# A change to a kernel

A Trainium2 kernel in raw Bass. Each change is traced through the code before it is run; then its result is given, and at the end why.

## The inputs

From the reference program:

~~~python
kernel_name = 'mk_conv_seq_d1_conv_nchw128_3d322e'
~~~

The reference program's inputs, by name, type and shape:

~~~text
x: float32 [32, 128, 56, 56]
L0_conv_w1: float32 [128, 128, 3, 3]
L0_conv_alpha1: float32 [1]
L0_conv_gamma1: float32 [128]
L0_conv_beta1: float32 [128]
L0_conv_w2: float32 [128, 128, 3, 3]
L0_conv_alpha2: float32 [1]
L0_conv_gamma2: float32 [128]
L0_conv_beta2: float32 [128]
~~~

## The kernel

This version passes the check below. Parts that the changes do not touch are left out, as marked.

~~~python
from contextlib import ExitStack
import concourse.bass as bass
import numpy as np
from concourse import mybir
F32 = mybir.dt.float32
F32R = mybir.dt.float32r
BF16 = mybir.dt.bfloat16
ALU = mybir.AluOpType
ACT = mybir.ActivationFunctionType
BN_EPS = 1e-5
Q_MIN, Q_MAX = -4.0, 3.0
ROUND = 12582912.0
SCALE = 24.0
SLOTS = 10
XBUFS = 6
def residual_block(nc, x, w1, alpha1, gamma1, beta1, w2, alpha2, gamma2, beta2, out):
    IMAGES, C, H, W = x.shape
    TAPS = w1.shape[2] * w1.shape[3]
    PIX = H * W
    TILES = 9
    WINO = 4 * TILES
    N = TILES * W
    CHUNKS = [(36, 43), (43, 50), (50, 56)]
    NC = len(CHUNKS)
    PITCH = W + 1
    LEAD = 1
    M = 6
    PAIRS = M // 2
    M_BANK = range(M)
    CHUNK_BANK = [6, 7, 6]
# ... lines 31 to 43 stand in the diff
    STEPS = 2 * IMAGES
    AHEAD = 3
    OWN_LOTS = SLOTS // XBUFS
    DRAM_LOT = -(-SLOTS // XBUFS)
    LOTS = IMAGES // XBUFS
    PADS = 2 * 4 + 2
    LSQ_G = float(np.float32(1.0) / np.sqrt(np.float32(float(C * C * TAPS) * Q_MAX)))
    assert C == 128 and CHUNKS[0][0] == WINO and CHUNKS[-1][1] == H and SLOTS % 2 == 0 and SPILL % 2 == 0
    xi = x.rearrange("b c h w -> b c (h w)")
    oi = out.rearrange("b c h w -> b c (h w)")
    y1_dram = nc.dram_tensor("conv1_spill", (SPILL, C, PIX), F32, kind="Internal").ap()
    y2_dram = nc.dram_tensor("conv2_spill", (SPILL, C, PIX), F32, kind="Internal").ap()
    with ExitStack() as ctx:
        def sb(name, shape, dt):
            return ctx.enter_context(nc.sbuf_tensor(name, shape, dt))
        def sem(name):
            return ctx.enter_context(nc.semaphore(name))
        slots = sb("slots", [C, SLOTS, W + PIX], F32)
        AT = [0, PIX, 2 * PIX, 3 * PIX, 4 * PIX, 5 * PIX]
        TEMPS = 5 * PIX + 2 * ((D_PLANE + 7) // 8 * 8)
        size = TEMPS + 4 * N
        assert WEIGHTS * C <= PIX and 6 * TILES * W <= PIX and V_PLANE <= PIX and size >= XBUFS * PIX
        base = (nc.sbuf_base + 31) // 32 * 32
        sb("plane_arena", [C, size], F32)
        def placed(name, n, dt, start):
            return nc.alloc_sbuf_tensor_at(name, [C, n], dt, offset=base + start * 4)
        w1T = nc.alloc_sbuf_tensor_at("w1T", [C, WEIGHTS, C], F32R, offset=base + AT[0] * 4)
        wT = [w1T, sb("w2T", [C, WEIGHTS, C], F32R)]
        q_rows = placed("q_rows", 4 * N, F32, AT[1])
        p_rows = placed("p_rows", 2 * N, F32, AT[1] + 4 * N)
        v_rows = placed("v_rows", M * N, F32, AT[2])
        v_plane = [placed(f"v_{part}", V_PLANE, F32R, AT[3 + k]) for k, part in enumerate(("hi", "lo"))]
        d_plane = [placed(f"d_{part}", D_PLANE, F32R, AT[5] + k * ((D_PLANE + 7) // 8 * 8))
                   for k, part in enumerate(("hi", "lo"))]
        m1, m3, d1, s1 = (placed(name, N, F32, TEMPS + k * N) for k, name in enumerate(("m1", "m3", "d1", "s1")))
        xbuf = [placed(f"xbuf{b}", PIX, F32, b * PIX) for b in range(XBUFS)]
        ident = sb("ident", [C, C], BF16)
        alpha_in = sb("alpha_in", [C, 2], F32)
        gb = sb("gamma_beta", [C, 4], F32)
        alpha = sb("alpha_s", [C, 2], F32)
        alpha_squared = sb("alpha_squared", [C, 2], F32)
        tiny = sb("tiny", [C, 16], F32)
        minus_half = sb("minus_half", [C, 1], F32)
        affine = sb("affine", [C, 2, 2], F32)
        squares = sb("squares", [C, (H - WINO) * W], BF16)
        sums = [sb(f"sums{b}", [C, COLS], F32) for b in range(2)]
        totals = sb("totals", [C, 2, COLS], F32)
        minus_shift = sb("minus_shift", [C, 2], F32)
        psum = ctx.enter_context(nc.psum_tensor("conv_psum", [C, 8, 512], F32))
        w_raw = [slots[:, SLOTS - 1, W + k * C * TAPS:W + (k + 1) * C * TAPS] for k in range(2)]
        w_int = [slots[:, SLOTS - 2, W + k * C * SUMS // 2:W + (k + 1) * C * SUMS // 2].bitcast(BF16)
# ... lines 95 to 98 left out
        x0_top_landed = sem("x0_top_landed")
        x0_rest_landed = sem("x0_rest_landed")
# ... lines 101 to 107 left out
        w_int_ready = [sem("w1_int_ready"), sem("w2_int_ready")]
        transposed = sem("transposed")
        wT_ready = sem("wT_ready")
        x_landed = [sem(f"x_landed{b}") for b in range(2)]
# ... lines 112 to 116 left out
        hi_ready = sem("hi_ready")
        lo_ready = sem("lo_ready")
        pool_lo_ready = sem("pool_lo_ready")
        relu_ready = sem("relu_ready")
        m_done = sem("m_done")
        m_copied = sem("m_copied")
        sums_ready = sem("sums_ready")
        rows_ready = sem("rows_ready")
        chunk_done = sem("chunk_done")
        evac_done = sem("evac_done")
        squared = sem("squared")
        totalled = sem("totalled")
# ... lines 129 to 137 left out
        HI = PAIRS + 1
        LO = 2
        PLO = 2
        SR = 6
        RR = 4
        def slot(p, r0=0, r1=H):
            a, b = (r0 + 1) * W, (r1 + 1) * W
            if isinstance(p, int):
                return slots[:, p % SLOTS, a:b]
# ... lines 147 to 152 stand in the diff
        def dram_image(t, i):
            if isinstance(i, int):
                return t[i]
            return t[bass.ds(i, 1)].rearrange("b c n -> c (b n)")
        def rows_of(ap):
            return ap.rearrange("c (r w) -> c r w", w=W)
        def window(plane, r0, r1):
            at = LEAD + r0 * PITCH
            return plane[:, at:at + (r1 - r0) * PITCH].rearrange("c (r w) -> c r w", w=PITCH)[:, :, 0:W]
        def run_length(rows):
            return (rows * PITCH - 1 + 1) // 2 * 2
        def run(plane, r0, r1, shift):
            at = LEAD + r0 * PITCH + shift
            return plane[:, at:at + run_length(r1 - r0)]
        def bank_run(bank, rows):
            return psum[:, bank, 0:run_length(rows)]
        def bank_rows(bank, rows):
            at = bank * 512 - min(bank, 1)
            flat = psum.rearrange("c b n -> c (b n)")[:, at:at + rows * PITCH]
            col = min(bank, 1)
            return flat.rearrange("c (r w) -> c r w", w=PITCH)[:, :, col:col + W]
        def pair_window(half, k):
# ... lines 175 to 184 stand in the diff
            return nc.vector.tensor_scalar(w_raw[k], w_raw[k], Q_MIN, ROUND, ALU.max, ALU.add)
        def integer_taps(k):
            return nc.vector.tensor_scalar(w_int[k][:, 0:TAPS * C].rearrange("o (t c) -> o c t", t=TAPS),
                                           w_raw[k].rearrange("o (c t) -> o c t", t=TAPS),
                                           ROUND, None, ALU.subtract)
        def sum_taps(k, link):
            g0, g1, g2 = (w_int[k][:, kh * 3 * C:(kh + 1) * 3 * C] for kh in range(3))
            a, b, c, d = (w_int[k][:, (TAPS + 3 * j) * C:(TAPS + 3 * j + 3) * C] for j in range(4))
            def stt(out, in0, scalar, in1):
                return nc.vector.scalar_tensor_tensor(out=out, in0=in0, scalar=scalar, in1=in1,
                                                      op0=ALU.mult, op1=ALU.add)
            link(stt(b, g2, 1.0, g0))
            link(stt(d, g2, 4.0, g0))
            link(stt(a, g1, 1.0, b))
            link(stt(b, g1, -1.0, b))
            link(stt(c, g1, 2.0, d))
            stt(d, g1, -2.0, d).then_inc(w_int_ready[k], 1)
        def in_lots(engine, first_lot, image):
# ... lines 203 to 206 left out
            for q in range(OWN_LOTS * XBUFS, DRAM_LOT * XBUFS):
                image(q, q // XBUFS, q % XBUFS, q >= SLOTS)
# ... lines 209 to 211 left out
            for q in range(LOTS * XBUFS, IMAGES):
# ... lines 213 to 215 left out
        def _(sp):
            def squared_through(g):
                sp.wait_ge(squared, g * NSQ + NSQ)
            for k, a in enumerate((alpha1, alpha2)):
# ... lines 220 to 237 stand in the diff
                sp.dma_start(slot(m), dram_image(xi, m)).then_inc(x_landed[b], 16)
            def phase1_store(k, b, lot):
                squared_through(k)
                if not (isinstance(lot, int) and lot == 0):
                    sp.wait_ge(y1_stored[b], lot * 16)
                sp.dma_start(dram_image(y1_dram, k), slot(k)).then_inc(y1_stored[b], 16)
            FIRST = SLOTS - AHEAD
# ... lines 245 to 247 left out
            with sp.Fori(0, (SPILL - FIRST) // 2) as i:
                for e in range(2):
                    phase1_load(i * 2 + (SLOTS + e), e, i * 2 + e, i)
                    phase1_store(i * 2 + (FIRST + e), (FIRST + e) % 2, i + (FIRST + e) // 2)
            for k in range(FIRST + (SPILL - FIRST) // 2 * 2, IMAGES - AHEAD):
                phase1_load(k + AHEAD, (k + AHEAD) % 2, k + AHEAD - SLOTS, (k + AHEAD - SLOTS) // 2)
                if k < SPILL:
                    phase1_store(k, k % 2, k // 2)
            for b in range(2):
                sp.wait_ge(y1_stored[b], 16 * (SPILL // 2))
            def phase2_load(m, b, old, lot):
                sp.wait_ge(relu_ready, (m - 2) * NR + NR)
                squared_through(old + IMAGES)
                sp.wait_ge(y2_stored[b], lot * 16 + 16)
                sp.dma_start(slot(m + SPILL), dram_image(y1_dram, old)).then_inc(y1_landed[b], 16)
            def phase2_store(k, b, lot):
                squared_through(k + IMAGES)
                if not (isinstance(lot, int) and lot == 0):
                    sp.wait_ge(y2_stored[b], lot * 16)
                sp.dma_start(dram_image(y2_dram, k), slot(k + SPILL)).then_inc(y2_stored[b], 16)
            for k in range(FIRST):
                phase2_store(k, k % 2, k // 2)
            with sp.Fori(0, (SPILL - FIRST) // 2) as i:
                for e in range(2):
                    phase2_load(i * 2 + (SLOTS + e), e, i * 2 + e, i)
                    phase2_store(i * 2 + (FIRST + e), (FIRST + e) % 2, i + (FIRST + e) // 2)
            for k in range(FIRST + (SPILL - FIRST) // 2 * 2, IMAGES - AHEAD):
                phase2_load(k + AHEAD, (k + AHEAD) % 2, k + AHEAD - SLOTS, (k + AHEAD - SLOTS) // 2)
                if k < SPILL:
                    phase2_store(k, k % 2, k // 2)
            def load_residual(q, b):
                sp.dma_start(xbuf[b][:, :], dram_image(xi, (q + 2 * SPILL) % IMAGES)).then_inc(res_landed[b], 16)
# ... lines 280 to 299 stand in the diff
                sp.wait_ge(added, q + (1 - XBUFS))
                load_residual(q, b)
                if spilled:
                    load_y2(q, i, b)
            in_lots(sp, 1, phase3_load)
            for b in range(XBUFS):
                sp.wait_ge(out_stored[b], 16 * len(range(b, IMAGES, XBUFS)))
        @block.gpsimd
        def _(pool):
            nc.gpsimd.memset(minus_half[:, :], -0.5).then_inc(half_ready, 1)
            nc.gpsimd.memset(ident[:, :], 0.0).then_inc(ident_zeroed, 1)
            pool.wait_ge(ident_zeroed, 1)
            nc.gpsimd.affine_select(out=ident[:, :], in_=ident[:, :], compare_op=ALU.not_equal, fill=1.0, base=0,
                                    pattern=[[-1, C]], channel_multiplier=1).then_inc(ident_ready, 1)
            for plane in (*v_plane, *d_plane):
                nc.gpsimd.memset(plane[:, 0:LEAD].bitcast(F32), 0.0).then_inc(pads_ready, 1)
                rows = (plane.shape[1] - LEAD) // PITCH
                nc.gpsimd.memset(plane[:, LEAD:LEAD + rows * PITCH].rearrange("c (r w) -> c r w", w=PITCH)
                                 [:, :, W:PITCH].bitcast(F32), 0.0).then_inc(pads_ready, 1)
            for plane in d_plane:
# ... lines 320 to 326 stand in the diff
            for k in range(2):
                with pool.Fori(k * IMAGES, (k + 1) * IMAGES) as g:
                    lo_of_pairs(g)
                pool.wait_ge(var_ready, k + 1)
                nc.gpsimd.tensor_tensor(tiny[:, 1:2], tiny[:, 0:1], minus_half[:, :], ALU.pow).then_inc(powed, 1)
        @block.scalar
# ... lines 333 to 355 stand in the diff
                    nc.scalar.copy(pair_window(0, k), pair_rows(k)).then_inc(hi_ready, 1)
            def hi_direct(g, p):
                if not (isinstance(g, int) and g == 0):
                    act.wait_ge(chunk_done, g * NC)
                nc.scalar.copy(window(d_plane[0], 0, D_ROWS),
                               rows_of(slot(p + SLOTS, WINO - 1))).then_inc(hi_ready, 1)
            def take_m(g, j):
                if not (isinstance(g, int) and g == 0):
                    act.wait_ge(sums_ready, g * SR + (2 * j + 2 - SR))
                act.wait_ge(m_done, g * M + (2 * j + 1))
                nc.scalar.copy(rows_of((m1, m3)[j][:, :]), bank_rows(M_BANK[2 * j], TILES)).then_inc(m_copied, 1)
            def take_chunk(g, p, b, j):
                r0, r1 = CHUNKS[j]
                col = 4 + j
                act.wait_ge(chunk_done, g * NC + (j + 1))
# ... lines 371 to 395 stand in the diff
                if not first:
                    square(g - 1, p + (SLOTS - 1), 1 - b, phase, 0)
                take_m(g, 1)
                if not first:
                    square(g - 1, p + (SLOTS - 1), 1 - b, phase, 1)
# ... lines 401 to 427 stand in the diff
                def relu_next():
                    if landed is not None:
# ... lines 430 to 444 stand in the diff
                for b in range(2):
                    phase2(i * 2 + b, b)
            with act.Fori((SLOTS - 2) // 2, (IMAGES - 2) // 2) as i:
                for b in range(2):
                    phase2(i * 2 + b, b, landed=i - ((SLOTS - 2) // 2 - 1))
            phase2(IMAGES - 2, 0)
            phase2(IMAGES - 1, 1, last=True)
            finish_phase(STEPS - 1, SPILL + IMAGES - 1, 1, 1)
            act.wait_ge(affine_ready, 2)
            def finish(q, i, b, spilled):
                act.wait_ge(added, q + 1)
                z = slot(q + 2 * SPILL)
# ... lines 457 to 460 left out
                act.dma_start(dram_image(oi, (q + 2 * SPILL) % IMAGES), z).then_inc(out_stored[b], 16)
# ... lines 462 to 465 left out
        def _(dve):
            steps = [0]
            def link(ins):
                steps[0] += 1
                ins.then_inc(dve_step, 1)
                dve.wait_ge(dve_step, steps[0])
            nc.vector.memset(slots[:, :, 0:W], 0.0).then_inc(zeros_ready, 1)
            nc.vector.memset(totals[:, :, :], 0.0).then_inc(zeros_ready, 1)
            dve.wait_ge(alpha_landed, 2 * 16)
            link(nc.vector.tensor_scalar(tiny[:, 4:6], alpha_in[:, :], LSQ_G, None, ALU.mult))
            link(nc.vector.tensor_tensor(tiny[:, 6:8], alpha_in[:, :], tiny[:, 4:6], ALU.subtract))
            link(nc.vector.tensor_tensor(alpha[:, :], tiny[:, 4:6], tiny[:, 6:8], ALU.add))
            nc.vector.reciprocal(tiny[:, 2:4], alpha[:, :]).then_inc(alpha_ready, 1)
            dve.wait_ge(alpha_ready, 1)
            link(nc.vector.tensor_scalar(alpha[:, :], alpha[:, :], 1.0 / SCALE, None, ALU.mult))
            link(nc.vector.tensor_tensor(alpha_squared[:, :], alpha[:, :], alpha[:, :], ALU.mult))
# ... lines 482 to 487 left out
            def q_of(j, n=1):
                return q_rows[:, :].rearrange("c (i f) -> c i f", f=4 * W)[:, :, j * W:(j + n) * W]
            def p_of(j):
                return p_rows[:, :].rearrange("c (i f) -> c i f", f=2 * W)[:, :, j * W:(j + 1) * W]
            def make_qp(g, p):
                at_least(v_ready, g * PAIRS)
                stt(q_rows[:, :], slot(p, -1, WINO - 1), -4.0, slot(p, 1, WINO + 1)).then_inc(qp_ready, 1)
                nc.vector.tensor_tensor(p_rows[:, :].rearrange("c (i f) -> c i f", f=2 * W), two_of_four(p, 0, 2),
                                        two_of_four(p, 0, 0), ALU.subtract).then_inc(qp_ready, 1)
            def make_v(g):
                v = [rows_of(v_rows[:, k * N:(k + 1) * N]) for k in range(M)]
# ... lines 499 to 504 left out
                stt(v[2], p_of(0), 2.0, p_of(1))
                stt(v[3], p_of(0), -2.0, p_of(1)).then_inc(v_ready, 1)
                at_least(pool_lo_ready, g * PLO)
                both = v_rows[:, 4 * N:6 * N].rearrange("c (two r w) -> c r two w", two=2, w=W)
# ... lines 509 to 519 stand in the diff
            m2, m3_bank, m4, m0, m5 = (bank_rows(M_BANK[k], TILES) for k in (1, 2, 3, 4, 5))
            def first_difference(g):
                at_least(rows_ready, g * RR)
                dve.wait_ge(m_copied, g * 2 + 1)
                dve.wait_ge(m_done, g * M + 2)
                nc.vector.tensor_tensor(rows_of(d1[:, :]), rows_of(m1[:, :]), m2, ALU.subtract).then_inc(sums_ready, 1)
                nc.vector.tensor_tensor(rows_of(s1[:, :]), rows_of(m1[:, :]), m2, ALU.add).then_inc(sums_ready, 1)
            def second_difference(g):
                dve.wait_ge(m_copied, g * 2 + 2)
                dve.wait_ge(m_done, g * M + 4)
                nc.vector.tensor_tensor(m3_bank, rows_of(m3[:, :]), m4, ALU.subtract).then_inc(sums_ready, 1)
            def second_sum(g):
                dve.wait_ge(sums_ready, g * SR + 3)
                nc.vector.tensor_tensor(m4, rows_of(m3[:, :]), m4, ALU.add).then_inc(sums_ready, 1)
            def rows_out(g, p, b):
                d, s = rows_of(d1[:, :]), rows_of(s1[:, :])
                d2, s2 = m3_bank, m4
                def row(r, in0, scalar, in1):
                    nc.vector.scalar_tensor_tensor(out=every_fourth(p, r), in0=in0, scalar=scalar, in1=in1,
                                                   op0=ALU.mult, op1=ALU.add,
                                                   accum_out=sums[b][:, r:r + 1]).then_inc(rows_ready, 1)
                row(1, d2, 2.0, d)
                dve.wait_ge(sums_ready, g * SR + 4)
                row(2, s2, 4.0, s)
                dve.wait_ge(rows_ready, g * RR + 1)
# ... lines 545 to 555 stand in the diff
                nc.vector.tensor_tensor(totals[:, phase, :], totals[:, phase, :], sums[b][:, :],
                                        ALU.add).then_inc(totalled, 1)
            def find_shift(g, phase):
                dve.wait_ge(rows_ready, g * RR + RR)
                link(nc.vector.reduce_sum(tiny[:, 13:14], sums[0][:, 0:4], mybir.AxisListType.X))
                nc.vector.tensor_scalar(minus_shift[:, phase:phase + 1], tiny[:, 13:14], -1.0 / (WINO * W), None,
                                        ALU.mult).then_inc(shift_ready, 1)
            def step(g, p, b, phase, first=False, input_ready=None):
# ... lines 564 to 582 stand in the diff
                al = alpha[:, phase:phase + 1]
                gm, be = (gb[:, 2 * phase + k:2 * phase + k + 1] for k in range(2))
                total, squares_total, off, var = (tiny[:, k:k + 1] for k in (13, 14, 8, 9))
                v, r, t, minus_mean = tiny[:, 0:1], tiny[:, 1:2], tiny[:, 10:11], tiny[:, 12:13]
                link(nc.vector.reduce_sum(total, totals[:, phase, 0:SUM_COLS], mybir.AxisListType.X))
                link(nc.vector.tensor_scalar(off, total, 1.0 / n, minus_shift[:, phase:phase + 1], ALU.mult, ALU.add))
                link(nc.vector.tensor_scalar(t, off, off, None, ALU.mult))
                link(nc.vector.reduce_sum(squares_total, totals[:, phase, SUM_COLS:COLS], mybir.AxisListType.X))
                link(nc.vector.scalar_tensor_tensor(out=var, in0=squares_total, scalar=1.0 / n, in1=t,
                                                    op0=ALU.mult, op1=ALU.subtract))
                link(nc.vector.tensor_scalar(t, var, 0.0, alpha_squared[:, phase:phase + 1], ALU.max, ALU.mult))
                nc.vector.tensor_scalar(v, t, BN_EPS, None, ALU.add).then_inc(var_ready, 1)
                link(nc.vector.tensor_scalar(minus_mean, total, -1.0 / n, None, ALU.mult))
                dve.wait_ge(small_landed, 4 * 16)
                link(nc.vector.tensor_scalar(tiny[:, 11:12], al, gm, None, ALU.mult))
                dve.wait_ge(var_ready, phase + 1)
                dve.wait_ge(powed, phase + 1)
                link(nc.vector.tensor_scalar(t, r, r, v, ALU.mult, ALU.mult))
                link(nc.vector.tensor_scalar(var, t, -0.5, 1.5, ALU.mult, ALU.add))
                link(nc.vector.tensor_scalar(affine[:, phase, 0:1], var, r, tiny[:, 11:12], ALU.mult, ALU.mult))
                nc.vector.tensor_scalar(affine[:, phase, 1:2], minus_mean, affine[:, phase, 0:1], be,
                                        ALU.mult, ALU.add).then_inc(affine_ready, 1)
            def phase1(n, b, lot, first=False):
                def x_ready():
                    dve.wait_ge(x_landed[1 - b], lot * 16 + 16)
                step(n, n, b, 0, first, x_ready)
            def first_planes(g, p):
                make_qp(g, p)
                make_v(g)
                lo_of_pair(g, 0)
# ... lines 613 to 632 stand in the diff
                for b in range(2):
                    phase1(i * 2 + b, b, i)
            phase1(IMAGES - 2, 0, (IMAGES - 2) // 2)
            step(IMAGES - 1, IMAGES - 1, 1, 0)
            add_totals(IMAGES - 1, 1, 0)
# ... lines 638 to 646 stand in the diff
            with dve.Fori(1, (IMAGES - 2) // 2) as i:
                for b in range(2):
                    phase2(i * 2 + b, b)
            phase2(IMAGES - 2, 0)
            step(STEPS - 1, SPILL + IMAGES - 1, 1, 1)
            add_totals(STEPS - 1, 1, 1)
            batchnorm_affine(1)
            dve.wait_ge(affine_ready, 2)
            def add_residual(q, i, b, spilled):
                dve.wait_ge(res_landed[b], i * 16 + 16)
                if spilled:
                    dve.wait_ge(y2_landed[b], (i - (-(-(SLOTS - b) // XBUFS) - 1)) * 16)
                z = slot(q + 2 * SPILL)
                nc.vector.scalar_tensor_tensor(out=z, in0=z, scalar=affine[:, 1, 0:1], in1=xbuf[b][:, :],
                                               op0=ALU.mult, op1=ALU.add).then_inc(added, 1)
# ... lines 662 to 679 stand in the diff
                        pe.wait_ge(pool_lo_ready, g * PLO + 1)
                    if k == 4:
                        pe.wait_ge(pool_lo_ready, g * PLO + 2)
                    if not first_step:
# ... lines 684 to 690 stand in the diff
                                                    w[:, M_WEIGHT[k] + kw, :],
                                                    run(v_plane[half], k * TILES, (k + 1) * TILES, kw - 1),
                                                    start=(kw == 0 and half == 0), stop=(kw == 2 and half == 1))
                    last.then_inc(m_done, 1)
# ... lines 695 to 701 stand in the diff
                    pe.wait_ge(evac_done, g * NC + 1)
                for n, (kh, kw) in enumerate(taps):
                    r0 = CHUNKS[j][0] + kh - 1
                    r1 = min(H, CHUNKS[j][1] + kh - 1)
                    for half in range(2):
                        last = nc.tensor.matmul(bank_run(CHUNK_BANK[j], r1 - r0),
                                                w[:, kh * 3 + kw, :],
# ... lines 709 to 729 stand in the diff
            convolve(IMAGES, wT[1])
            convolve(IMAGES + 1, wT[1])
            with pe.Fori(IMAGES // 2 + 1, IMAGES) as i:
                for b in range(2):
                    convolve(i * 2 + b, wT[1])
_INS = ["x", "L0_conv_w1", "L0_conv_alpha1", "L0_conv_gamma1", "L0_conv_beta1",
        "L0_conv_w2", "L0_conv_alpha2", "L0_conv_gamma2", "L0_conv_beta2"]
def kernel(**inputs):
# ... lines 738 to 741 left out
    for name in _INS:
        a = np.ascontiguousarray(inputs[name])
        arrays[f"in_{name}"] = a
        args.append(nc.dram_tensor(f"in_{name}", a.shape, mybir.dt.from_np(a.dtype), kind="ExternalInput").ap())
    o = nc.dram_tensor("out", arrays["in_x"].shape, F32, kind="ExternalOutput").ap()
# ... lines 747 to 749 left out
~~~

## The check

Each version is built for the chip and then run in the instruction-level simulator with its race detector on. The run must end, and the outputs must be finite and agree with the reference within bounds. A version can fail by a data race, a semaphore race, a deadlock, NaN or inf, wrong values, a read of memory that it has not written, or a refusal by the build. The simulator fills memory that was never written with NaN and refuses most reads of bytes that still belong to an earlier tile.

## Change 1, to the kernel above

~~~diff
--- before.py
+++ after.py
@@ -31,13 +31,12 @@
     D_ROWS = H - WINO + 1
     D_PLANE = LEAD + D_ROWS * PITCH + 1
     V_PLANE = LEAD + M * TILES * PITCH
-    RELU_PARTS = [(0, WINO + 1), (WINO + 1, H)]
+    RELU_PARTS = [(WINO - 1, H), (0, WINO - 1)]
     NR = len(RELU_PARTS)
     SUMS = TAPS + 12
     WEIGHTS = TAPS + 15
     M_WEIGHT = [12, 15, 18, 21, 9, 6]
-    SQUARES = [(WINO, H), (0, WINO // 2), (WINO // 2, WINO)]
-    NSQ = len(SQUARES)
+    NSQ = 3
     SUM_COLS = 4 + NC
     COLS = SUM_COLS + NSQ
     SPILL = IMAGES - SLOTS
@@ -147,6 +146,9 @@
             return slots[:, bass.ds(p % SLOTS, 1), a:b].rearrange("c s n -> c (s n)")
         def every_fourth(p, r0):
             return slot(p, 0, WINO).rearrange("c (r four w) -> c r four w", four=4, w=W)[:, :, r0, :]
+        def outer_two(p):
+            rows = slot(p, 0, WINO).rearrange("c (r four w) -> c r four w", four=4, w=W)
+            return rows[:, :, 0:4:3, :]
         def two_of_four(p, r0, first):
             rows = slot(p, r0, r0 + WINO).rearrange("c (r n) -> c r n", n=4 * W)
             return rows[:, :, first * W:(first + 2) * W]
@@ -175,10 +177,12 @@
             return window(v_plane[half], 2 * k * TILES, 2 * (k + 1) * TILES)
         def pair_rows(k):
             return rows_of(v_rows[:, 2 * k * N:2 * (k + 1) * N])
-        W_LOTS = [(0, 8), (8, 16), (16, SUMS)]
-        W_BANK = [5, 0]
+        W_LOTS = [[(0, 8), (8, 9), (9, 17), (17, SUMS)], [(0, 8), (8, 16), (16, SUMS)]]
+        W_BANK = [[0, 1, 2, 3], [7, 7, 7]]
+        W2_FIRST = 3
+        TAKES = 6
         def w_bank(k, h):
-            return psum[:, W_BANK[k] + h, :].bitcast(BF16)
+            return psum[:, W_BANK[k][h], :].bitcast(BF16)
         def clip_taps(k):
             return nc.vector.tensor_scalar(w_raw[k], w_raw[k], tiny[:, 2 + k:3 + k], Q_MAX, ALU.mult, ALU.min)
         def round_taps(k):
@@ -220,18 +224,18 @@
                 sp.dma_start(alpha_in[:, k:k + 1], a.rearrange("(a n) -> a n", a=1).to_broadcast([C, 1])
                              ).then_inc(alpha_landed, 16)
             sp.dma_start(w_raw[0], w1.rearrange("o c a b -> o (c a b)")).then_inc(w_landed[0], 16)
-            top = (WINO + 1) * W
-            sp.dma_start(slot(0, 0, WINO + 1), xi[0, :, 0:top]).then_inc(x0_top_landed, 16)
-            sp.dma_start(slot(0, WINO + 1, H), xi[0, :, top:PIX]).then_inc(x0_rest_landed, 16)
+            top = (WINO - 1) * W
+            sp.dma_start(slot(0, WINO - 1, H), xi[0, :, top:PIX]).then_inc(x0_rest_landed, 16)
+            sp.dma_start(slot(0, 0, WINO - 1), xi[0, :, 0:top]).then_inc(x0_top_landed, 16)
             sp.dma_start(slot(1), xi[1]).then_inc(x_landed[1], 16)
             sp.dma_start(w_raw[1], w2.rearrange("o c a b -> o (c a b)")).then_inc(w_landed[1], 16)
             sp.dma_start(slot(2), xi[2]).then_inc(x_landed[0], 16)
             def phase1_load(m, b, old=None, lot=None):
                 sp.wait_ge(v_ready, (m - 2) * PAIRS + PAIRS)
                 if isinstance(m, int) and m == SLOTS - 2:
-                    sp.wait_ge(wT_ready, 2 * 6)
+                    sp.wait_ge(wT_ready, 2 * TAKES)
                 if isinstance(m, int) and m == SLOTS - 1:
-                    sp.wait_ge(w_int_ready[1], 1)
+                    sp.wait_ge(w_int_ready[1], 2)
                 if old is not None:
                     squared_through(old)
                     sp.wait_ge(y1_stored[b], lot * 16 + 16)
@@ -280,20 +284,19 @@
             def load_y2(q, i, b):
                 sp.wait_ge(out_stored[(b - SLOTS) % XBUFS], (i + ((b - SLOTS) // XBUFS + 1)) * 16)
                 sp.dma_start(slot(q + 2 * SPILL), dram_image(y2_dram, q - SLOTS)).then_inc(y2_landed[b], 16)
-            last_step = STEPS - 1
             sp.wait_ge(m_done, IMAGES * M + 1)
             load_residual(0, 0)
             sp.wait_ge(v_ready, STEPS * PAIRS)
             load_residual(1, 1)
-            sp.wait_ge(lo_ready, last_step * LO + 1)
+            sp.wait_ge(lo_ready, STEPS * LO)
             sp.wait_ge(pool_lo_ready, STEPS * PLO)
             load_residual(2, 2)
+            sp.wait_ge(chunk_done, STEPS * NC)
+            sp.wait_ge(sums_ready, STEPS * SR)
+            load_residual(5, 5)
             sp.wait_ge(m_done, STEPS * M)
             load_residual(3, 3)
             load_residual(4, 4)
-            sp.wait_ge(chunk_done, STEPS * NC)
-            sp.wait_ge(rows_ready, STEPS * RR)
-            load_residual(5, 5)
             for b in range(2):
                 sp.wait_ge(y2_stored[b], 16 * (SPILL // 2))
             def phase3_load(q, i, b, spilled):
@@ -320,7 +323,7 @@
                 nc.gpsimd.memset(plane[:, D_PLANE - 1:D_PLANE].bitcast(F32), 0.0).then_inc(pads_ready, 1)
             def lo_of_pairs(g):
                 for k in (1, 2):
-                    pool.wait_ge(hi_ready, g * HI + (k + 1))
+                    pool.wait_ge(hi_ready, g * HI + (k + 2))
                     nc.gpsimd.tensor_tensor(pair_window(1, k), pair_rows(k), pair_window(0, k).bitcast(F32),
                                             ALU.subtract).then_inc(pool_lo_ready, 1)
             pool.wait_ge(half_ready, 1)
@@ -333,23 +336,35 @@
         def _(act):
             for k, v in enumerate((gamma1, beta1, gamma2, beta2)):
                 act.dma_start(gb[:, k:k + 1], v.rearrange("(c n) -> c n", n=1)).then_inc(small_landed, 16)
-            def take_weights(k):
-                def take(first, end, h, plane, scale):
-                    n = end - first
-                    nc.scalar.activation(wT[k][:, first:end, :],
-                                         w_bank(k, h)[:, plane * C:(plane + n) * C].rearrange("c (t o) -> c t o", o=C),
-                                         ACT.Copy, scale=scale).then_inc(wT_ready, 1)
-                act.wait_ge(transposed, 3 * k + 1)
-                take(0, 8, 0, 0, SCALE)
-                take(9, 12, 0, 0, SCALE / 4)
-                act.wait_ge(transposed, 3 * k + 2)
-                take(8, 9, 1, 0, SCALE)
-                take(12, 18, 1, 1, -SCALE / 6)
-                take(18, 19, 1, 7, SCALE / 24)
-                act.wait_ge(transposed, 3 * k + 3)
-                take(19, 24, 2, 0, SCALE / 24)
-            def hi_pairs(g):
-                for k in range(PAIRS):
+            def take(k, h, first, end, plane, scale):
+                n = end - first
+                nc.scalar.activation(wT[k][:, first:end, :],
+                                     w_bank(k, h)[:, plane * C:(plane + n) * C].rearrange("c (t o) -> c t o", o=C),
+                                     ACT.Copy, scale=scale).then_inc(wT_ready, 1)
+            def take_w1():
+                act.wait_ge(transposed, 1)
+                take(0, 0, 0, 8, 0, SCALE)
+                act.wait_ge(transposed, 2)
+                take(0, 1, 8, 9, 0, SCALE)
+                take(0, 0, 9, 12, 0, SCALE / 4)
+                act.wait_ge(transposed, 3)
+                take(0, 2, 12, 18, 0, -SCALE / 6)
+                take(0, 2, 18, 20, 6, SCALE / 24)
+                act.wait_ge(transposed, 4)
+                take(0, 3, 20, 24, 0, SCALE / 24)
+            def take_w2(h):
+                act.wait_ge(transposed, len(W_LOTS[0]) + h + 1)
+                if h == 0:
+                    take(1, 0, 0, 8, 0, SCALE)
+                    take(1, 0, 9, 12, 0, SCALE / 4)
+                if h == 1:
+                    take(1, 1, 8, 9, 0, SCALE)
+                    take(1, 1, 12, 18, 1, -SCALE / 6)
+                    take(1, 1, 18, 19, 7, SCALE / 24)
+                if h == 2:
+                    take(1, 2, 19, 24, 0, SCALE / 24)
+            def hi_pairs(g, pairs=range(PAIRS)):
+                for k in pairs:
                     act.wait_ge(v_ready, g * PAIRS + (k + 1))
                     if not (isinstance(g, int) and g == 0):
                         act.wait_ge(m_done, g * M + (2 * k + 2 - M))
@@ -371,25 +386,34 @@
                 nc.scalar.activation(rows_of(slot(p + SLOTS, r0, r1)), bank_rows(CHUNK_BANK[j], r1 - r0), ACT.Identity,
                                      accum_out=sums[b][:, col:col + 1]).then_inc(evac_done, 1)
             def square(g, p, b, phase, part):
-                r0, r1 = SQUARES[part]
                 if not (isinstance(g, int) and g * NSQ + part == 0):
                     act.wait_ge(squared, g * NSQ + part)
                 if part == 0:
                     act.wait_ge(evac_done, g * NC + NC)
+                    y, n = slot(p + SLOTS, WINO, H), (H - WINO) * W
+                    into = squares[:, 0:n]
+                elif part == 1:
+                    act.wait_ge(rows_ready, g * RR + 2)
+                    y, n = two_of_four(p + SLOTS, 0, 1), 2 * N
+                    into = squares[:, 0:n].rearrange("c (r n) -> c r n", n=2 * W)
                 else:
                     act.wait_ge(rows_ready, g * RR + RR)
+                    y, n = outer_two(p + SLOTS), 2 * N
+                    into = squares[:, 0:n].rearrange("c (r two w) -> c r two w", two=2, w=W)
                 col = SUM_COLS + part
-                nc.scalar.activation(squares[:, 0:(r1 - r0) * W], slot(p + SLOTS, r0, r1), ACT.Square,
+                nc.scalar.activation(into, y, ACT.Square,
                                      bias=minus_shift[:, phase:phase + 1],
                                      accum_out=sums[b][:, col:col + 1]).then_inc(squared, 1)
             def relu(m, part):
                 y = slot(m + SPILL, *RELU_PARTS[part])
                 nc.scalar.activation(y, y, ACT.Relu, bias=affine[:, 0, 1:2],
                                      scale=affine[:, 0, 0:1]).then_inc(relu_ready, 1)
-            def step(g, p, b, phase, first=False, second=False, last=False, relu_next=None):
-                hi_direct(g, p)
-                if not first:
-                    take_chunk(g - 1, p + (SLOTS - 1), 1 - b, NC - 1)
+            def step(g, p, b, phase, first=False, second=False, last=False, input_ready=None, relu_next=None,
+                     w2_lot=None):
+                if not last:
+                    input_ready()
+                    hi_direct(g + 1, p + 1)
+                take_chunk(g, p, b, NC - 1)
                 take_m(g, 0)
                 if second:
                     act.wait_ge(shift_ready, phase + 1)
@@ -401,27 +425,36 @@
                     square(g - 1, p + (SLOTS - 1), 1 - b, phase, 2)
                 if not last:
                     hi_pairs(g + 1)
+                if w2_lot is not None:
+                    take_w2(w2_lot)
                 if relu_next is not None:
                     relu_next()
-                for j in range(NC - 1):
-                    take_chunk(g, p, b, j)
+                if not last:
+                    if not first:
+                        act.wait_ge(totalled, g)
+                    for j in range(NC - 1):
+                        take_chunk(g + 1, p + 1, 1 - b, j)
             def finish_phase(g, p, b, phase):
-                take_chunk(g, p, b, NC - 1)
                 for part in range(NSQ):
                     square(g, p, b, phase, part)
-            take_weights(0)
+            def phase1(n, b, lot, **kind):
+                def x_ready():
+                    act.wait_ge(x_landed[1 - b], lot * 16 + 16)
+                step(n, n, b, 0, input_ready=x_ready, **kind)
+            act.wait_ge(x0_rest_landed, 16)
+            hi_direct(0, 0)
+            take_w1()
             hi_pairs(0)
-            act.wait_ge(x0_rest_landed, 16)
-            step(0, 0, 0, 0, first=True)
-            step(1, 1, 1, 0, second=True)
-            for n in range(2, 5):
-                step(n, n, n % 2, 0)
-            take_weights(1)
-            step(5, 5, 1, 0)
+            for j in range(NC - 1):
+                take_chunk(0, 0, 0, j)
+            phase1(0, 0, 0, first=True)
+            phase1(1, 1, 0, second=True)
+            for n in range(2, 6):
+                phase1(n, n % 2, n // 2, w2_lot=n - W2_FIRST if n >= W2_FIRST else None)
             with act.Fori(3, (IMAGES - 2) // 2) as i:
                 for b in range(2):
-                    step(i * 2 + b, i * 2 + b, b, 0)
-            step(IMAGES - 2, IMAGES - 2, 0, 0)
+                    phase1(i * 2 + b, b, i)
+            phase1(IMAGES - 2, 0, (IMAGES - 2) // 2)
             step(IMAGES - 1, IMAGES - 1, 1, 0, last=True)
             finish_phase(IMAGES - 1, IMAGES - 1, 1, 0)
             def phase2(m, b, first=False, second=False, last=False, landed=None):
@@ -430,15 +463,21 @@
                         act.wait_ge(y1_landed[b], landed * 16)
                     for part in range(NR):
                         relu(m + 2, part)
-                act.wait_ge(relu_ready, m * NR + NR)
-                step(m + IMAGES, m + SPILL, b, 1, first, second, last,
+                def relu_over():
+                    act.wait_ge(relu_ready, m * NR + 2 * NR)
+                step(m + IMAGES, m + SPILL, b, 1, first, second, last, relu_over,
                      None if isinstance(m, int) and m >= IMAGES - 2 else relu_next)
             act.wait_ge(affine_ready, 1)
             relu(0, 0)
+            act.wait_ge(relu_ready, 1)
+            hi_direct(IMAGES, SPILL)
             relu(0, 1)
-            hi_pairs(IMAGES)
             relu(1, 0)
             relu(1, 1)
+            hi_pairs(IMAGES, (0,))
+            take_chunk(IMAGES, SPILL, 0, 0)
+            hi_pairs(IMAGES, (1, 2))
+            take_chunk(IMAGES, SPILL, 0, 1)
             phase2(0, 0, first=True)
             phase2(1, 1, second=True)
             with act.Fori(1, (SLOTS - 2) // 2) as i:
@@ -509,11 +548,11 @@
                 q4 = q_rows[:, :].rearrange("c (i four w) -> c i four w", four=4, w=W)
                 nc.vector.tensor_tensor(both, q4[:, :, 2:4, :], q4[:, :, 0:2, :], ALU.subtract).then_inc(v_ready, 1)
             def lo_of_pair(g, k):
-                dve.wait_ge(hi_ready, g * HI + (k + 1))
+                dve.wait_ge(hi_ready, g * HI + (k + 2))
                 nc.vector.tensor_tensor(pair_window(1, k), pair_rows(k), pair_window(0, k).bitcast(F32),
                                         ALU.subtract).then_inc(lo_ready, 1)
             def lo_direct(g, p):
-                dve.wait_ge(hi_ready, g * HI + HI)
+                dve.wait_ge(hi_ready, g * HI + 1)
                 nc.vector.tensor_tensor(window(d_plane[1], 0, D_ROWS), rows_of(slot(p, WINO - 1)),
                                         window(d_plane[0], 0, D_ROWS).bitcast(F32),
                                         ALU.subtract).then_inc(lo_ready, 1)
@@ -545,11 +584,11 @@
                 stt(d, d2, 8.0, d).then_inc(sums_ready, 1)
                 dve.wait_ge(rows_ready, g * RR + 2)
                 stt(s, s2, 1.0, s).then_inc(sums_ready, 1)
-                dve.wait_ge(m_done, g * M + M)
-                dve.wait_ge(sums_ready, g * SR + 5)
-                row(3, m5, 1.0, d)
+                dve.wait_ge(m_done, g * M + 5)
                 dve.wait_ge(sums_ready, g * SR + 6)
                 row(0, m0, 1.0, s)
+                dve.wait_ge(m_done, g * M + M)
+                row(3, m5, 1.0, d)
             def add_totals(g, b, phase):
                 dve.wait_ge(squared, g * NSQ + NSQ)
                 at_least(totalled, g)
@@ -564,19 +603,18 @@
                 if input_ready is not None:
                     input_ready()
                     make_qp(g + 1, p + 1)
-                lo_direct(g, p)
-                if input_ready is not None:
+                    lo_direct(g + 1, p + 1)
                     make_v(g + 1)
                 first_difference(g)
                 second_difference(g)
                 if input_ready is not None:
                     lo_of_pair(g + 1, 0)
                 second_sum(g)
+                if not first:
+                    add_totals(g - 1, 1 - b, phase)
                 rows_out(g, p, b)
                 if first:
                     find_shift(g, phase)
-                else:
-                    add_totals(g - 1, 1 - b, phase)
             def batchnorm_affine(phase):
                 dve.wait_ge(totalled, IMAGES * (phase + 1))
                 n = float(IMAGES * PIX)
@@ -613,20 +651,23 @@
             dve.wait_ge(w_landed[0], 16)
             link(clip_taps(0))
             link(round_taps(0))
-            link(integer_taps(0))
+            integer_taps(0).then_inc(w_int_ready[0], 1)
+            lo_direct(0, 0)
+            dve.wait_ge(w_int_ready[0], 1)
             sum_taps(0, link)
             dve.wait_ge(zeros_ready, 2)
             dve.wait_ge(x0_top_landed, 16)
             first_planes(0, 0)
             phase1(0, 0, 0, first=True)
-            phase1(1, 1, 0)
             dve.wait_ge(w_landed[1], 16)
             link(clip_taps(1))
             link(round_taps(1))
+            phase1(1, 1, 0)
+            integer_taps(1).then_inc(w_int_ready[1], 1)
             phase1(2, 0, 1)
-            link(integer_taps(1))
+            dve.wait_ge(w_int_ready[1], 1)
+            sum_taps(1, link)
             phase1(3, 1, 1)
-            sum_taps(1, link)
             phase1(4, 0, 2)
             phase1(5, 1, 2)
             with dve.Fori(3, (IMAGES - 2) // 2) as i:
@@ -638,9 +679,10 @@
             batchnorm_affine(0)
             def phase2(m, b, first=False):
                 def relu_over():
-                    dve.wait_ge(relu_ready, m * NR + (NR + 1))
+                    dve.wait_ge(relu_ready, m * NR + 2 * NR)
                 step(m + IMAGES, m + SPILL, b, 1, first, relu_over)
-            dve.wait_ge(relu_ready, 1)
+            lo_direct(IMAGES, SPILL)
+            dve.wait_ge(relu_ready, NR)
             first_planes(IMAGES, SPILL)
             phase2(0, 0, first=True)
             phase2(1, 1)
@@ -662,18 +704,17 @@
             in_lots(dve, 0, add_residual)
         @block.tensor
         def _(pe):
-            def transpose_weights(k):
-                pe.wait_ge(w_int_ready[k], 1)
-                for h, (first, end) in enumerate(W_LOTS):
-                    for t in range(first, end):
-                        last = nc.tensor.transpose(w_bank(k, h)[:, (t - first) * C:(t - first + 1) * C],
-                                                   w_int[k][:, t * C:(t + 1) * C], ident[:, :])
-                    last.then_inc(transposed, 1)
+            def transpose_lot(k, h):
+                first, end = W_LOTS[k][h]
+                for t in range(first, end):
+                    last = nc.tensor.transpose(w_bank(k, h)[:, (t - first) * C:(t - first + 1) * C],
+                                               w_int[k][:, t * C:(t + 1) * C], ident[:, :])
+                last.then_inc(transposed, 1)
             def products(g, w):
                 first_step = isinstance(g, int) and g == 0
                 for k in range(M):
                     if k == 0:
-                        pe.wait_ge(lo_ready, g * LO + 1)
+                        pe.wait_ge(lo_ready, g * LO + 2)
                         if not first_step:
                             pe.wait_ge(m_copied, g * 2 - 1)
                     if k == 2:
@@ -684,7 +725,7 @@
                         if k in (1, 2, 3):
                             pe.wait_ge(sums_ready, g * SR - (0, 4, 1, 0)[k])
                         if k in (4, 5):
-                            pe.wait_ge(rows_ready, g * RR - (k - 4))
+                            pe.wait_ge(rows_ready, g * RR - (5 - k))
                     for kw in range(3):
                         for half in range(2):
                             last = nc.tensor.matmul(bank_run(M_BANK[k], TILES),
@@ -695,7 +736,7 @@
             taps = sorted(((kh, kw) for kh in range(3) for kw in range(3)), key=lambda t: t != (1, 1))
             def chunk(g, j, w):
                 if j == 0:
-                    pe.wait_ge(lo_ready, g * LO + LO)
+                    pe.wait_ge(lo_ready, g * LO + 1)
                     if not (isinstance(g, int) and g == 0):
                         pe.wait_ge(evac_done, g * NC)
                 if j == 2:
@@ -709,21 +750,35 @@
                                                 run(d_plane[half], r0 - WINO + 1, r1 - WINO + 1, kw - 1),
                                                 start=(n == 0 and half == 0), stop=(n == TAPS - 1 and half == 1))
                 last.then_inc(chunk_done, 1)
-            def convolve(g, w):
-                products(g, w)
+            def convolve(g, w, between=None):
                 for j in range(NC):
                     chunk(g, j, w)
+                if between is not None:
+                    between()
+                products(g, w)
+            def rest_of_w1():
+                pe.wait_ge(w_int_ready[0], 2)
+                transpose_lot(0, 2)
+                transpose_lot(0, 3)
+                pe.wait_ge(wT_ready, TAKES)
+            def lot_of_w2(n):
+                def transposes():
+                    pe.wait_ge(w_int_ready[1], 2)
+                    pe.wait_ge(evac_done, n * NC + 2)
+                    transpose_lot(1, n - W2_FIRST)
+                return transposes
             pe.wait_ge(ident_ready, 1)
-            transpose_weights(0)
-            pe.wait_ge(wT_ready, 6)
+            pe.wait_ge(w_int_ready[0], 1)
+            transpose_lot(0, 0)
+            transpose_lot(0, 1)
+            pe.wait_ge(wT_ready, 2)
             pe.wait_ge(pads_ready, PADS)
-            for n in range(5):
-                convolve(n, wT[0])
-            pe.wait_ge(m_copied, 5 * 2)
-            pe.wait_ge(sums_ready, 5 * SR - 1)
-            transpose_weights(1)
-            pe.wait_ge(wT_ready, 2 * 6)
-            convolve(5, wT[0])
+            convolve(0, wT[0], rest_of_w1)
+            for n in range(1, 6):
+                if n > W2_FIRST:
+                    pe.wait_ge(wT_ready, TAKES + (2, 5)[n - 1 - W2_FIRST])
+                convolve(n, wT[0], lot_of_w2(n) if n >= W2_FIRST else None)
+            pe.wait_ge(wT_ready, 2 * TAKES)
             with pe.Fori(3, IMAGES // 2) as i:
                 for b in range(2):
                     convolve(i * 2 + b, wT[0])
~~~

### Trace

1. Hunks in order.
 - RELU_PARTS becomes [(35, 56), (0, 35)]; SQUARES goes, NSQ = 3.
 - `outer_two` is a new view of rows 0 and 3 of every four.
 - W_LOTS and W_BANK: w1 gets four lots in banks 0 to 3, w2 three lots in bank 7; TAKES = 6.
 - SP: the image 0 DMAs split at row 35, rest first; the wait on `w_int_ready[1]` changes, and the residual loads are reordered.
 - Pool and DVE: `hi_ready` offsets move by one, because `hi_direct` now comes before the pairs.
 - ACT: `take_w1`, `take_w2`, `hi_pairs` over a subset, `square` over row sets, `step` running the direct chunks one step ahead, and new prologues.
 - DVE: rows_out order, place of `lo_direct`, place of `add_totals`, and weight preparation interleaved.
 - PE: `transpose_lot`, `products` waiting for LO 2, chunks before products, `rest_of_w1` between them, and `lot_of_w2`.

2. Weight lots. SUMS = 9 + 12 = 21. The w1 lots hold taps 0-7, 8, 9-16 and 17-20. Eight taps of 128 bf16 are 2048 bytes, one bank. `take(0, 2, 12, 18, 0, ...)` reads taps 9-14, `take(0, 2, 18, 20, 6, ...)` reads taps 15-16, and `take(0, 3, 20, 24, 0, ...)` reads taps 17-20. The old mapping sent tap 15 to weight 18 and taps 16-20 to weights 19-23, so the values match. The w1 takes number six. The w2 takes number 2 + 3 + 1 = 6. Both match TAKES.

3. Squares. `outer_two` covers 9 × 2 × 56 = 1008 elements, and so does `two_of_four(p, 0, 1)` for rows 1 and 2. `squares` has 20 × 56 = 1120 columns, so both fit. Part 1 waits for `rows_ready` at g·RR + 2, and rows 1 and 2 are the first two issued by `rows_out`. The outer rows wait for RR = 4. All 36 rows are covered once.

4. Image 0 load. `hi_direct(0, 0)` reads `slot(p + SLOTS, WINO - 1)`, rows 35 to 55, which is D_ROWS = 21 rows. ACT first does `act.wait_ge(x0_rest_landed, 16)`, and that DMA writes exactly `slot(0, WINO - 1, H)`. DVE's `lo_direct(0, 0)` reads the same rows after `hi_ready` 1, which follows that wait. `first_planes` follows the wait on `x0_top_landed`, and its rows 35 and 36 are ordered through `hi_ready`. No unordered read there.

5. Does PE transpose taps that are still being written? `integer_taps(0).then_inc(w_int_ready[0], 1)` completes taps 0-8. PE waits for 1 and reads taps 0-8 for lots 0 and 1. `sum_taps` writes taps 9 onwards, disjoint from them, and its last operation raises the semaphore to 2. Lots 2 and 3 wait for 2. Closed by `pe.wait_ge(w_int_ready[0], 2)`.

6. Banks at the start. PE writes bank 0, then bank 1, and raises `transposed` to 1 and 2. ACT reads bank 0 after 1 while PE writes bank 1; these are different banks. PE then does `pe.wait_ge(wT_ready, 2)`: ACT's first two takes, weights 0-7 and 8. Chunks use weights `kh * 3 + kw`, 0 to 8, so these suffice. ACT's third take reads bank 0 and writes weights 9-11, while PE's chunks are in banks 6 and 7 and read other weights. No collision.

7. PE's queue for step 0 is `convolve(0, wT[0], rest_of_w1)`. Its body is `for j in range(NC): chunk(g, j, w)`, then `between()`, then `products`.
 - chunk 0: waits `lo_ready` ≥ 1, supplied by `lo_direct(0, 0)`; with g = 0 there is no evac wait. It writes bank 6 and `chunk_done` = 1.
 - chunk 1: writes bank 7, `chunk_done` = 2.
 - chunk 2: `if j == 2:` is followed by `pe.wait_ge(evac_done, g * NC + 1)`, that is `evac_done` ≥ 1. Bank 6 is reused, so the wait has no exemption for g = 0.
 - Only after chunk 2 does `rest_of_w1` issue lots 2 and 3, which raise `transposed` to 3 and 4.

8. Who raises `evac_done` to 1? Its increment is in `take_chunk`. The first call on ACT is in the prologue, in this order: `hi_direct(0, 0)`, `take_w1()`, `hi_pairs(0)`, then `for j in range(NC - 1): take_chunk(0, 0, 0, j)`. Can `take_w1()` finish without PE passing chunk 2?
 - `act.wait_ge(transposed, 1)`: satisfied by lot 0; `wT_ready` = 1.
 - `act.wait_ge(transposed, 2)`: satisfied by lot 1; `wT_ready` reaches 3.
 - `act.wait_ge(transposed, 3)`: lot 2 is needed. PE issues it in `rest_of_w1`, behind chunk 2.
 The printed increments of `transposed` are all in `transpose_lot`, and before this point only lots 0 and 1 ran, so it stays at 2.

9. The cycle is closed. ACT stands at `transposed` ≥ 3 with `evac_done` = 0. PE stands at `evac_done` ≥ 1 with `transposed` = 2. Each wait sits in its engine's own instruction stream, ahead of the instruction that the other needs. The Trainium skill (PSUM page) says that the ScalarE queue is strict FIFO. TensorE's reorder window (TensorE page) pulls only LDWEIGHTS ahead, while matmuls, and a transpose is one, stay in program order. Neither engine can step round. The cycle does not depend on timing.

10. The other engines follow. DVE reaches `lo_of_pair(0, 0)` in `first_planes` and waits for `hi_ready` ≥ 2, but `hi_pairs(0)` is behind `take_w1`. Pool waits for `hi_ready` ≥ 3. SP waits for `v_ready` ≥ 6 before loading image 3, and only 3 arrive. None of them can raise `evac_done` or `transposed`.

11. Remaining places, briefly. The w2 lots go to bank 7 after `evac_done` n·NC + 2, meaning chunk 1 of step n has been evacuated, and later chunks wait for `wT_ready` 8, 11 and 12. These counts match takes of 2, 3 and 1. `products` for k = 4 waits rows_ready −1 and for k = 5 waits −0. Bank 4 holds m4... more exactly, M_BANK[4] holds m0, read by `row(0)`, third in order, and M_BANK[5] holds m5, read fourth. Both agree with the new order. These run only after the blocked point.

12. Weighing. The accesses before the block (steps 4 to 6) are ordered, and the new views are in range. The fault met first, on every schedule, is the wait cycle of steps 7 to 9 in the very first step: chunk 2 of image 0 needs an evacuation that ACT issues only after weight lots which PE transposes only after chunk 2. The forecast is a hang.

Verdict before the run: it deadlocks (chance of passing: 2 in 100).

### Result

The version deadlocked.

~~~text
DeadlockException: Deadlock detected!
simulate(): machine quiescent with 52 timeline(s) still parked — deadlock:
  core 0 I-2366: parked on SemWait { wait: SyncWait { sync_type: semaphore, id: 127, ant_name: Some("hi_ready"), wait_mode: sem_ge_imm, wait_value: Some(2), wait_reg: None }, receive_overhead_ns: 7 }
  core 0 I-3702: parked on SemWait { wait: SyncWait { sync_type: semaphore, id: 136, ant_name: Some("evac_done"), wait_mode: sem_ge_imm, wait_value: Some(1), wait_reg: None }, receive_overhead_ns: 29 }
~~~

## Trying a fix

Steps 7 to 10 hold. The message's `evac_done` wait for 1 is PE's, before chunk 2 of image 0; its `hi_ready` wait for 2 is DVE's `lo_of_pair(0, 0)`. ACT must evacuate chunk 0 before waiting for `transposed` 3, but after `make_qp` has read row 36.

~~~diff
--- before.py
+++ after.py
@@ -348,4 +348,5 @@
                 take(0, 1, 8, 9, 0, SCALE)
                 take(0, 0, 9, 12, 0, SCALE / 4)
+            def take_rest_of_w1():
                 act.wait_ge(transposed, 3)
                 take(0, 2, 12, 18, 0, -SCALE / 6)
@@ -448,4 +449,5 @@
             for j in range(NC - 1):
                 take_chunk(0, 0, 0, j)
+            take_rest_of_w1()
             phase1(0, 0, 0, first=True)
             phase1(1, 1, 0, second=True)
~~~

ACT evacuates chunks 0 and 1 after three takes, so PE passes `evac_done` 1, runs chunk 2 and transposes lots 2 and 3. `hi_pairs(0)` still precedes the evacuations, so row 36 is overwritten only after `v_ready` 3. `wT_ready` still reaches TAKES before products write banks 0 to 3. The counts of later steps agree with their waits; the main risk is a race in code never reached before, perhaps resting on a left-out line. Chance of passing: 86 in 100.

The patched version passed the check.

The run confirms that the reordered `take_rest_of_w1()` cures the hang and that no second fault shows in the simulator; the patched version was not run on a chip. The try's "ACT must evacuate chunk 0 before waiting for `transposed` 3" is too strong: PE could instead issue lots 2 and 3 before chunk 2. That `v_ready` 3 comes only after `make_qp` has read row 36 rests on `first_planes`, which issues `make_qp` on DVE before `make_v`, whose instructions raise `v_ready`. No wait was loosened; the patch gives up taking those lots before `hi_pairs(0)` and the first two evacuations.

## Why change 1 failed

The deciding rule is the code's wait order: an increment must not stand behind a wait that needs it. The TensorE page keeps matmuls in program order and the PSUM page makes ScalarE's queue strict FIFO, so a chip would hang too (not run). Before the change `transpose_weights(0)` issued every lot, and PE waited for all six takes, before any chunk.

The trace in hindsight. The forecast was right, by the right cause. Steps 7 to 9 decided it, and step 10 also foresaw the `hi_ready` ≥ 2 park. Step 11 has a false phrase, which the same step corrects: "Bank 4 holds m4", but `m4` is `M_BANK[3]`, bank 3, and bank 4 holds `m0`. Step 1's "`hi_ready` offsets move by one" holds only for the pair waits: the wait in `lo_direct` moves from g·HI + 4 to g·HI + 1. No second fault was named, and none showed. The patched version's pass settles that the accesses checked in steps 4 to 6 and 11 satisfy the simulator.

To carry over. When work is moved behind another stage on one engine's queue, as these weight transposes were moved behind the chunks, follow each wait in that stage to its increment on the other engine and check that nothing ahead of that increment needs the moved work, starting with the first step.
